# A change to a kernel

A Trainium2 kernel in Tile for eight cores. Each change is traced through the code before it is run; then its result is given, and at the end why.

## The inputs

From the reference program:

~~~python
kernel_name = 'mk_decoder_postln_d1_seqx_r2_85cf12'
~~~

The reference program's inputs, by name, type and shape, before any split over the cores:

~~~text
x: bfloat16 [8, 512, 512]
ctx_1024: bfloat16 [8, 512, 512]
L0_attn_w_attn: bfloat16 [1024, 512]
L0_attn_b_attn: bfloat16 [1024]
L0_attn_w_k2: bfloat16 [512, 512]
L0_attn_b_k2: bfloat16 [512]
L0_attn_w_proj: bfloat16 [512, 512]
L0_attn_b_proj: bfloat16 [512]
L0_xattn_Wv: bfloat16 [32, 32]
L0_xattn_Wk: bfloat16 [32, 32]
L0_xattn_Wq: bfloat16 [32, 32]
L0_xattn_Wo: bfloat16 [512, 512]
L0_xattn_bo: bfloat16 [512]
L0_ffn_gate_w: bfloat16 [512, 8]
L0_ffn_w0: bfloat16 [512, 512]
L0_ffn_b0: bfloat16 [512]
L0_ffn_w1: bfloat16 [512, 512]
L0_ffn_b1: bfloat16 [512]
~~~

## The kernel

This version passes the check below. Parts that the changes do not touch are left out, as marked.

~~~python
from concourse import mybir
import concourse.bass as bass
dt = mybir.dt
A = mybir.AluOpType
AF = mybir.ActivationFunctionType
BF, F32 = dt.bfloat16, dt.float32
SCALE = 1.0 / (32.0 ** 0.5)
CSCALE = 1.0 / (512.0 ** 0.5)
EPS = 1e-5
GROUPS = [list(range(8))]
def input_shard_spec():
    ax = ("core_a", "core_b", "hbm")
    b = (ax, None, None)
    w = (ax, None)
    q = (("core_a", "core_b"), "hbm")
    return {"x": b, "ctx_1024": b, "L0_attn_w_k2": q, "L0_attn_w_proj": q, "L0_xattn_Wo": w,
            "L0_ffn_w0": w, "L0_ffn_w1": w}
SWITCH = 109
BIAS = {}
class Slot:
    def __init__(self, tag, shape, dtype=F32):
        self.tag, self.shape, self.dtype = tag, shape, dtype
        self.obj, self.users, self.first = None, [], None
    def __getitem__(self, k):
        return self.obj[k]
class Op:
    __slots__ = ("alts", "fn", "pe", "deps", "succ", "tiles", "lat", "prio", "end", "eng", "left", "name", "seq", "floor", "grp", "path", "mode")
class Graph:
    LAT = {"PE": 190, "ACT": 110, "DVE": 110, "POOL": 110, "SP": 100, "DMA": 0}
    TICK = 3413.33
    def __init__(self, caps, t0):
        self.ops, self.lastw, self.readers = [], {}, {}
        self.caps, self.t0 = caps, t0
        self.cur, self.bias = None, {}
    def add(self, alts, fn, r=(), w=(), pe=None, lat=0, name="", bias=0, floor=0, mode="F", sw=0):
        o = Op()
        if isinstance(alts, tuple):
            alts = [alts]
        o.alts, o.fn, o.pe, o.lat, o.name, o.prio, o.floor = alts, fn, pe, lat, name, bias, floor
        o.grp, o.mode = self.cur, (mode, sw * SWITCH)
        o.seq, o.end, o.eng, o.succ = len(self.ops), None, None, []
        deps = set()
        for k in r:
            if k in self.lastw:
                deps.add(self.lastw[k])
        for k in w:
            if k in self.lastw:
                deps.add(self.lastw[k])
            deps.update(self.readers.get(k, ()))
        for k in r:
            self.readers.setdefault(k, []).append(o)
        for k in w:
            self.lastw[k] = o
            self.readers[k] = []
        deps.discard(o)
        o.deps = deps
        o.tiles = []
        for k in list(r) + list(w):
            if isinstance(k, Slot) and k not in o.tiles:
                o.tiles.append(k)
                k.users.append(o)
                if k.first is None:
                    k.first = o
        for d in deps:
            d.succ.append(o)
        self.ops.append(o)
        return o
    def pe_cols(self, pe):
        return sum(max(n + 5, 56) for n, _ in pe)
    def dur0(self, o):
        return self.pe_cols(o.pe) * 0.513 if o.pe else min(d for _, d in o.alts)
# ... lines 72 to 85 left out
    def lat(self, d, eng):
        if d.eng == eng:
            return d.lat + (0 if eng == "PE" else 60)
        return d.lat + self.LAT[d.eng] + (70 if eng == "PE" else 0)
    def schedule(self, start, dummy=None, loaded={}):
# ... lines 91 to 100 left out
        order = []
        def slot_time(tag, n):
            spare = self.caps[tag] - len(occ[tag])
            if n <= spare:
                return 0
            ts = sorted(max(self.rel(u, ul) for u, ul in [(u, x) for u in x.users])
                        for x in occ[tag] if all(u.end is not None for u in x.users))
            return ts[n - spare - 1] if len(ts) >= n - spare else None
        while ready:
# ... lines 110 to 134 left out
            s, d, o, e = pick
            if e == "PE" and dummy and s - free["PE"] > 130:
                st = slot_time("w", 1)
                if st is not None and st <= free["PE"]:
                    gap = s - free["PE"] - 20
                    k = int((free["PE"] + self.t0) // self.TICK)
                    p = 0.8333 if self.wc.get(k - 1, 0) < 3060 else 0.513
                    n = int(min(512, gap / p))
                    free["PE"] = self.pe_run(free["PE"], [(n, 1.0)])
                    order.append((dummy, n, None))
                    continue
            ready.remove(o)
            o.eng = e
# ... lines 148 to 151 left out
            free[e] = o.end
            for x in o.tiles:
                if x.first is o:
                    if len(occ[x.tag]) >= self.caps[x.tag]:
                        done = [y for y in occ[x.tag] if all(u.end is not None for u in y.users)]
                        occ[x.tag].remove(min(done, key=lambda y: max(self.rel(u, y) for u in y.users)))
                    occ[x.tag].append(x)
            order.append((o, e, s))
            for q in o.succ:
                q.left -= 1
                if q.left == 0:
                    ready.append(q)
        assert all(o.end is not None for o in self.ops), [o.name for o in self.ops if o.end is None][:5]
        self.order = order
        self.makespan = max(o.end + o.lat for o in self.ops)
        return order
    def rel(self, u, _):
        return u.end + (self.LAT[u.eng] if u.eng else 0)
def kernel(tc, ins, outs):
    nc = tc.nc
    ins = {k: v[tuple(slice(None) for _ in v.shape)] for k, v in ins.items()}
    out = outs[0]
    x = ins["x"][0]
    ctx = ins["ctx_1024"][0]
    with (
        tc.sbuf_pool(name="const", bufs=1) as cp,
        tc.sbuf_pool(name="work", bufs=1) as wp,
        tc.psum_pool(name="ps", bufs=1) as pp,
    ):
        CAPS = {"s": 1, "o": 1, "w": 3, "pr": 5, "wT": 4, "tka": 2, "x1": 2, "x1T": 4, "x1b": 4, "yc": 2, "ycT": 3,
                "x2": 4, "x2T": 4, "th": 2, "u": 4, "lg": 3, "sm": 3, "gd": 2, "mv": 4, "x3": 2, "x3h": 2, "woT": 1, "cT": 2, "acc": 4}
        EC = {"ACT": nc.scalar, "DVE": nc.vector, "POOL": nc.gpsimd}
        def const(name, shape, dtype=BF):
            return cp.tile(shape, dtype, name=name)
        xn = const("xn", [128, 4, 512])
        wag = [Slot("acc", [128, 2, 512], BF) for g in range(4)]
        for a in wag:
            a.obj = wp.tile(a.shape, a.dtype, name="acc_t", tag="acc", bufs=CAPS["acc"])
            a.first = "loaded"
        bias12 = const("bias12", [12, 128])
        wsh = const("wsh", [128, 3, 512])
        wvbd = const("wvbd", [128, 128])
        xs = const("xs", [128, 4, 512])
        cn = const("cn", [128, 4, 512])
        wk32 = const("wk32", [32, 2, 32])
        brow = const("brow", [128, 2, 512])
        frow = const("frow", [128, 2, 512])
        gw = const("gw", [128, 4, 8])
        warm = const("warm", [128, 512])
        ident = const("ident", [128, 128])
        negm = const("negm", [128, 128])
        smask = const("smask", [128, 128])
        bdmask = const("bdmask", [128, 128])
        abd = const("abd", [128, 128])
        mhalf = const("mhalf", [128, 1], F32)
        xv = const("xv", [128, 4, 16, 33])
        cv = const("cv", [128, 4, 16, 33])
        act0 = const("act0", [128, 1], F32)
        xT = const("xT", [128, 4, 512])
        bq = const("bq", [128, 12], F32)
        bk2 = const("bk2", [128, 4], F32)
        qT = const("qT", [128, 4, 512])
        kT = const("kT", [128, 4, 512])
        nqT = const("nqT", [128, 4, 512])
        kaT = const("kaT", [128, 4, 512])
        kan = const("kan", [128, 4, 3, 128])
        maT = const("maT", [128, 4, 4, 512])
        ya = const("ya", [128, 4, 4, 128])
        E = const("E", [128, 4, 4, 128])
        yT = const("yT", [128, 4, 512])
        S = const("S", [128, 4, 3, 128])
        xb = const("xb", [128, 4, 512])
        ckT = const("ckT", [128, 4, 512])
        wall0 = const("wall0", [128, 8, 4, 128])
        wall1 = const("wall1", [128, 8, 12, 64])
        wsrc0 = const("wsrc0", [128, 512])
        wsrc1 = const("wsrc1", [128, 768])
        rall = const("rall", [128, 128], F32)
        every = [const(f"every{i}", [128, 8, 512 if i < 3 else 256]) for i in range(5)]
        evs = [wall0[:].rearrange("p r c o -> p r (c o)"), wall1[:].rearrange("p r c o -> p r (c o)")]
        evs += [every[i][:] for i in range(5)]
        def load():
            dma = nc.sync.dma_start
            xr = x.rearrange("(t p) d -> p t d", p=128)
            wav = ins["L0_attn_w_attn"].rearrange("(s g p) d -> p s g d", p=128, s=2)
            for t in range(0, 4, 2):
                dma(xn[:, t:t + 2, :], xr[:, t:t + 2, :])
            dma(wag[0][:, :, :], wav[:, :, 0, :])
            dma(bias12[0:8, :], ins["L0_attn_b_attn"].rearrange("(c p) -> c p", p=128))
            dma(bias12[8:12, :], ins["L0_attn_b_k2"].rearrange("(c p) -> c p", p=128))
            dma(wsh[:, 0, 0:256], ins["L0_attn_w_k2"])
            dma(wsh[:, 0, 256:512], ins["L0_attn_w_proj"])
            dma(wag[1][:], wav[:, :, 1, :])
            dma(xs[:, 0:3, :], x[1:385, :].rearrange("(t p) d -> p t d", p=128))
            dma(xs[0:127, 3, :], x[385:512, :])
            dma(wag[2][:], wav[:, :, 2, :])
            dma(wag[3][:], wav[:, :, 3, :])
            for r in range(4):
                dma(wvbd[32 * r:32 * r + 32, 32 * r:32 * r + 32], ins["L0_xattn_Wv"])
            dma(wsh[0:64, 2, :], ins["L0_xattn_Wo"])
            dma(wsh[0:64, 1, :], ins["L0_ffn_w0"])
            dma(wsh[64:128, 1, :], ins["L0_ffn_w1"])
            dma(wk32[:, 0, :], ins["L0_xattn_Wk"])
            dma(wk32[:, 1, :], ins["L0_xattn_Wq"])
            dma(cn[:], ctx.rearrange("(t p) d -> p t d", p=128))
            dma(brow[:, 0, :], ins["L0_attn_b_proj"].partition_broadcast(128))
            dma(brow[:, 1, :], ins["L0_xattn_bo"].partition_broadcast(128))
            dma(frow[:, 0, :], ins["L0_ffn_b0"].partition_broadcast(128))
            dma(frow[:, 1, :], ins["L0_ffn_b1"].partition_broadcast(128))
            dma(gw[:], ins["L0_ffn_gate_w"].rearrange("(c p) e -> p c e", p=128))
        def constants():
            v, g = nc.vector, nc.gpsimd
            v.memset(warm[:], 0.0)
            v.memset(mhalf[:], -0.5)
            nc.scalar.activation(act0[:], mhalf[:], AF.Exp)
            v.memset(wvbd[:], 0.0)
            v.memset(xs[:, 3, :], 0.0)
            v.memset(bdmask[:], 0.0)
            v.memset(abd[:], 0.0)
            for r in range(4):
                v.memset(bdmask[32 * r:32 * r + 32, 32 * r:32 * r + 32], 1.0)
            v.memset(xv[:, :, :, 32:33], 1.0)
            v.memset(cv[:, :, :, 32:33], 1.0)
            for m, fill, val, op, base in ((ident, 0.0, 1.0, A.is_equal, 0), (negm, -1e30, 0.0, A.is_ge, 0),
                                           (smask, 0.0, 1.0, A.is_ge, -1)):
                g.memset(m[:], val)
                g.affine_select(m[:], m[:], pattern=[[1, 128]], compare_op=op, fill=fill, base=base,
                                channel_multiplier=-1)
        MAIN = [(0, 0), (0, 1), (1, 0), (0, 2), (1, 1), (2, 0), (3, 0), (1, 2), (2, 1), (3, 1), (2, 2), (3, 2)]
        G = Graph(CAPS, 5200.0)
        mm = nc.tensor.matmul
        P = ("PE", 0)
        def copy(e, dst, src):
            if e == "ACT":
                nc.scalar.activation(dst, src, AF.Copy)
            else:
                EC[e].tensor_copy(dst, src)
        def T4(n=4):
            return [(128, 1.0)] * n
        def MM(n, c=512):
            return [(c, 1.0)] * n
        for t in range(4):
            G.add(("POOL", 550), lambda e, t=t: nc.gpsimd.tensor_copy(
                xv[:, t, :, 0:32], xn[:, t, :].rearrange("p (h d) -> p h d", d=32)), w=[("xv", t)],
                floor=6300 if t < 2 else 7300, name="xv", bias=3000)
        for c in range(4):
            ps = Slot("w", [128, 512], BF)
            for h in range(2):
                def f(e, c=c, ps=ps, h=h):
                    for t in range(2 * h, 2 * h + 2):
                        nc.tensor.transpose(ps[:, 128 * t:128 * t + 128], xn[:, t, 128 * c:128 * c + 128], ident[:])
                G.add(P, f, w=[ps], pe=T4(2), floor=6400 if h == 0 else 7300, name=f"xT{c}")
            G.add([("DVE", 335), ("ACT", 480)], lambda e, c=c, ps=ps: copy(e, xT[:, c, :], ps[:]),
                  r=[ps], w=[("xT", c)], name="xTe")
        xTk = [("xT", c) for c in range(4)]
        psb = Slot("w", [128, 16], BF)
        G.add(P, lambda e: nc.tensor.transpose(psb[:, 0:12], bias12[:], ident[0:12, 0:12]), w=[psb], pe=[(16, 1.0)],
              floor=8900, name="bias")
        def f(e):
            nc.vector.tensor_copy(bq[:], psb[:, 0:12])
            nc.vector.tensor_scalar(bk2[:], bq[:, 8:12], 0.01 * SCALE, None, A.mult)
        G.add(("DVE", 250), f, r=[psb], w=["bq"], name="bq")
        def qk(g):
            wTs = []
            for s in range(2):
                ps, wT = Slot("w", [128, 4, 128], BF), Slot("wT", [128, 4, 128], BF)
                def f(e, s=s, ps=ps):
                    for c in range(4):
                        nc.tensor.transpose(ps[:, c, :], wag[g][:, s, 128 * c:128 * c + 128], ident[:])
                G.add(P, f, r=[wag[g]], w=[ps], pe=T4(), floor=[8300, 10000, 12300, 13100][g], name=f"waT{g}{s}")
                G.add([("ACT", 480), ("DVE", 335)], lambda e, ps=ps, wT=wT: copy(e, wT[:], ps[:]), r=[ps], w=[wT],
                      name="waTe")
                wTs.append(wT)
            for s in range(2):
                ps, wT = Slot("w", [128, 512]), wTs[s]
                for h in range(2):
                    def f(e, ps=ps, wT=wT, h=h):
                        for c in range(2 * h, 2 * h + 2):
                            mm(ps[:], lhsT=wT[:, c, :], rhs=xT[:, c, :], start=(c == 0), stop=(c == 3))
                    G.add(P, f, r=[wT, ("xT", 2 * h), ("xT", 2 * h + 1)], w=[ps], pe=MM(2), name=f"qk{g}{s}")
                def f(e, s=s, ps=ps):
                    dst, b = (qT, kT)[s][:, g, :], bq[:, 4 * s + g:4 * s + g + 1]
                    if e == "ACT":
                        nc.scalar.activation(dst, ps[:], AF.Identity, bias=b)
                    else:
                        nc.vector.tensor_scalar(dst, ps[:], b, None, A.add)
                G.add([("DVE", 660), ("ACT", 570)], f, r=[ps, "bq"], w=[("qT", "kT")[s] + str(g)], name="qke")
            G.add(("DVE", 600), lambda e: nc.vector.scalar_tensor_tensor(
                nqT[:, g, :], qT[:, g, :], 0.02, qT[:, g, :], A.mult, A.min), r=[f"qT{g}"], w=[f"nq{g}"], name="nq")
        def send(i, src, names, keys, dur, floor=0, pool=300):
            def f(e):
                cc = gat["cc"]
                inc = cc.remote_dma_broadcast_einops(evs[i], src(), remote_sem=cc.sems[i], repeat="R p f -> S p R f")
                cc.wait_inc(cc.sems[i], inc, acquire=[evs[i]])
            G.add(("POOL", pool), f, r=keys, w=names, lat=150, name=f"send{i}")
            G.add(("DMA", dur), None, w=names + ["sq"], lat=1400, name="sendx", floor=floor)
        gat = {}
        def shard_t(i, n, floor):
            ps = Slot("w", [128, 4, 128], BF)
            def f(e):
                for c in range(4):
                    nc.tensor.transpose(ps[:, c, 0:n], wsh[0:n, i, 128 * c:128 * c + 128], ident[0:n, 0:n])
            G.add(P, f, w=[ps], pe=T4(), floor=floor, name="sh")
            return ps
        def share0():
            ps = shard_t(0, 128, 9100)
            G.add([("DVE", 335), ("ACT", 480)], lambda e: copy(e, wsrc0[:].rearrange("p (c o) -> p c o", c=4), ps[:]),
                  r=[ps], w=["wsrc0"], name="she")
            send(0, lambda: wsrc0[:], ["wall0"], ["wsrc0"], 2910, 11600)
        def share1():
            ps, woT = shard_t(2, 64, 13800), Slot("woT", [128, 256], BF)
            G.add([("DVE", 200), ("ACT", 270)],
                  lambda e: copy(e, woT[:].rearrange("p (c o) -> p c o", c=4), ps[:, :, 0:64]), r=[ps], w=[woT], name="she")
            p1 = shard_t(1, 128, 15200)
            G.add([("DVE", 335), ("ACT", 480)],
                  lambda e: copy(e, wsrc1[:, 0:512].rearrange("p (c o) -> p c o", c=4), p1[:]), r=[p1], w=["wsrc1a"],
                  name="she")
            p2 = Slot("w", [128, 256])
            G.add(P, lambda e: mm(p2[:], lhsT=wvbd[:], rhs=woT[:], start=True, stop=True), r=[woT], w=[p2],
                  pe=MM(1, 256), name="wov")
            G.add([("DVE", 335), ("ACT", 270)], lambda e: copy(e, wsrc1[:, 512:768], p2[:]), r=[p2], w=["wsrc1b"],
                  name="she")
            send(1, lambda: wsrc1[:], ["wall1"], ["wsrc1a", "wsrc1b"], 4370, 17700)
        k2w = lambda g, c: wall0[:, 2 * g + c // 2, c % 2, :]
        pjw = lambda c: wall0[:, c // 2::2, 2 + c % 2, :]
        ffw = lambda e, c: wall1[:, :, 2 * c + e, :]
        wow = lambda c: wall1[:, :, 8 + c, :]
        def k2(g):
            ps, tka = Slot("w", [128, 512]), Slot("tka", [128, 512], BF)
            for hh in range(2):
                def f(e, hh=hh):
                    for c in range(2 * hh, 2 * hh + 2):
                        mm(ps[:], lhsT=k2w(g, c), rhs=xT[:, c, :], start=(c == 0), stop=(c == 3))
                G.add(P, f, r=["wall0"] + xTk, w=[ps], pe=MM(2), name=f"k2{g}")
            G.add(("ACT", 570), lambda e: nc.scalar.activation(tka[:], ps[:], AF.Tanh, bias=bk2[:, g:g + 1],
                                                               scale=0.01 * SCALE), r=[ps, "bq"], w=[tka], name="tka")
            G.add([("DVE", 200), ("POOL", 577)], lambda e: EC[e].tensor_scalar(
                kaT[:, g, :], tka[:], 1.0, -0.5 * SCALE, A.add, A.mult), r=[tka], w=[f"ka{g}"], name="kaT")
            pk = Slot("w", [128, 3, 128], BF)
            def f(e):
                for t in range(3):
                    nc.tensor.transpose(pk[:, t, :], kaT[:, g, 128 * t:128 * t + 128], ident[:])
# ... lines 394 to 396 left out
            def f(e):
                for t in range(4):
                    ts = slice(128 * t, 128 * t + 128)
                    for r in range(4):
                        rs = slice(32 * r, 32 * r + 32)
                        mm(pm[:, r, ts], lhsT=kaT[rs, g, ts], rhs=nqT[rs, g, ts], start=(t == 0), stop=(t == 3),
                           skip_group_check=True)
# ... lines 404 to 413 left out
                    G.add(("DVE", 602), lambda e, mv=mv, r=r: nc.vector.tensor_tensor(
                        mv, pm[:, r, :].rearrange("p (n t) -> p n t", t=128),
                        smask[:].unsqueeze(1).to_broadcast([128, 4, 128]), A.mult), r=[pm], w=[f"ma{g}{r}"],
                        name="mae")
        BLK = [[(0, 0), (1, 0), (1, 1)], [(2, 0), (2, 1), (2, 2)], [(3, 0), (3, 1), (3, 2), (3, 3)]]
        def normalize(po, nh, rcol, dst):
            rd = rall[:, rcol:rcol + nh]
            pv = po[:, 0:33 * nh].rearrange("p (i d) -> p i d", d=33)
            nc.vector.reciprocal(rd, pv[:, :, 32])
            nc.vector.tensor_tensor(dst, pv[:, :, 0:32], rd.unsqueeze(2).to_broadcast([128, nh, 32]), A.mult)
        def a_step(g, i, pemask):
# ... lines 425 to 430 left out
            def f(e):
                for k, (t, j) in enumerate(BLK[i]):
                    for r in range(4):
                        mm(ss[:, r, 128 * k:128 * k + 128], lhsT=kT[32 * r:32 * r + 32, g, 128 * j:128 * j + 128],
                           rhs=qT[32 * r:32 * r + 32, g, 128 * t:128 * t + 128], start=(k == 0),
                           stop=(k == n - 1 and not pemask), skip_group_check=True)
                if pemask:
                    for r in range(4):
                        for k in diag:
                            mm(ss[:, r, 128 * k:128 * k + 128], lhsT=ident[:], rhs=negm[:], start=False,
                               stop=(k == diag[-1]), skip_group_check=True)
            G.add(P, f, r=[f"qT{g}", f"kT{g}"], w=[ss, "Sc"], mode="R",
                  pe=[(128, 1.0)] * n + ([(128, 1.0)] * (4 * len(diag)) if pemask else []), name=f"S{g}{i}")
            for p in range(2):
# ... lines 445 to 448 left out
                if not pemask:
                    def f(e, pr=pr):
                        v = pr[:].rearrange("p r (k t) -> p r k t", t=128)
                        v = v[:, :, 0:3:2, :] if i == 0 else v[:, :, n - 1:n, :]
                        nc.gpsimd.affine_select(v, v, pattern=[[0, 2], [0, len(diag)], [1, 128]], compare_op=A.is_ge,
                                                fill=0.0, base=0, channel_multiplier=-1)
                    G.add(("POOL", 580 if i == 0 else 350), f, w=[pr], name="amask")
                def f(e, p=p, pr=pr):
                    for k, (t, j) in enumerate(BLK[i]):
                        for rr in range(2):
                            r = 2 * p + rr
                            o = 33 * (4 * (t - t0) + r)
                            mm(po[:, o:o + 33], lhsT=pr[:, rr, 128 * k:128 * k + 128], rhs=xv[:, j, 4 * g + r, :],
                               start=(p == 0 and k == 0 and rr == 0), stop=(p == 1 and k == n - 1 and rr == 1),
                               skip_group_check=True)
                G.add(P, f, r=[pr] + [("xv", j) for j in range(4)], w=[po, "PVc"], pe=[(33, 1.0)] * (2 * n), name=f"PV{g}{i}")
            keys = [f"ya{g}{t}" for t in range(t0, t0 + nt)]
            G.add(("DVE", 470 if nt == 2 else 300), lambda e: normalize(
                po, 4 * nt, 16 * g + 4 * t0, ya[:, g, t0:t0 + nt, :].rearrange("p t (r d) -> p (t r) d", d=32)),
                r=[po], w=keys, name="anorm")
            G.add([("POOL", 620 if nt == 2 else 380), ("DVE", 200 if nt == 2 else 130)],
                  lambda e: EC[e].tensor_tensor(E[:, g, t0:t0 + nt, :], ya[:, g, t0:t0 + nt, :],
                                                xs[:, t0:t0 + nt, 128 * g:128 * g + 128], A.subtract),
                  r=keys, w=[f"E{g}{t}" for t in range(t0, t0 + nt)], name="E", floor=12500)
        def yt(g, half):
            nb = [0] if half == 0 else [1, 2]
            pss = Slot("w", [128, 2, 128])
            def f(e):
                for k, b in enumerate(nb):
                    mm(pss[:, k, :], lhsT=kan[:, g, b, :], rhs=E[:, g, b, :], start=(k == 0), stop=(k == len(nb) - 1),
                       skip_group_check=True)
            G.add(P, f, r=[f"kan{g}"] + [f"E{g}{b}" for b in nb], w=[pss], pe=T4(len(nb)), name="st")
            G.add(("DVE", 200 if half == 0 else 340), lambda e: nc.vector.tensor_tensor(
                S[:, g, nb[0]:nb[0] + len(nb), :], pss[:, 0:len(nb), :],
                bdmask[:].unsqueeze(1).to_broadcast([128, len(nb), 128]), A.mult), r=[pss],
                w=[f"S{g}{b}" for b in nb], name="ste")
            ps = Slot("w", [128, 256])
            bl = [0] if half == 0 else [0, 1, 2]
            ts = [2 * half, 2 * half + 1]
            def f(e):
                for i, t in enumerate(ts):
                    mm(ps[:, 128 * i:128 * i + 128], lhsT=ya[:, g, t, :], rhs=ident[:], start=(i == 0), stop=False,
                       skip_group_check=True)
                for i, t in enumerate(ts):
                    for r in range(4):
                        mm(ps[32 * r:32 * r + 32, 128 * i:128 * i + 128], lhsT=E[:, g, t, 32 * r:32 * r + 32],
                           rhs=maT[:, g, r, 128 * t:128 * t + 128], start=False, stop=False, skip_group_check=True,
                           tile_position=(0, 32 * r))
                for b in bl:
                    lo = max(0, b + 1 - 2 * half)
                    mm(ps[:, 128 * lo:256], lhsT=S[:, g, b, :],
                       rhs=nqT[:, g, 256 * half + 128 * lo:256 * half + 256], start=False, stop=(b == bl[-1]),
                       skip_group_check=True)
            G.add(P, f, r=[f"ya{g}{t}" for t in ts] + [f"E{g}{t}" for t in ts] + [f"ma{g}{r}" for r in range(4)]
                  + [f"S{g}{b}" for b in bl] + [f"nq{g}"], w=[ps],
                  pe=[(128, 1.0)] * 2 + [(128, 4.0)] * 2 + [(128, 1.0)] * (1 if half == 0 else 5), name="yt", sw=2)
            G.add([("DVE", 270), ("ACT", 270)], lambda e: copy(e, yT[:, g, 256 * half:256 * half + 256], ps[:]), r=[ps],
                  w=[f"yT{g}{half}"], name="yte")
        def ln_stats(src):
            mv = Slot("mv", [128, 10], F32)
            def f(e):
                nc.vector.bn_stats(mv[:, 0:6], src[:])
                nc.vector.bn_aggr(mv[:, 6:8], mv[:, 0:6])
                nc.vector.tensor_scalar(mv[:, 8:9], mv[:, 7:8], EPS, None, A.add)
            G.add(("DVE", 980), f, r=[src], w=[mv], name="ln1")
            G.add(("POOL", 510), lambda e: nc.gpsimd.tensor_tensor(mv[:, 9:10], mv[:, 8:9], mhalf[:], A.pow), w=[mv],
                  name="ln2")
            return mv
        def residual(ps, res, key):
            acc = Slot("acc", [128, 512], F32)
            G.add(("DVE", 602), lambda e: nc.vector.tensor_tensor(acc[:], ps[:], res(), A.add), r=[ps, key], w=[acc],
                  name="res")
            return acc
        def layernorm(src, dst):
            mv = ln_stats(src)
            G.add(("DVE", 460), lambda e: nc.vector.tensor_scalar(
                dst[:], src[:], mv[:, 6:7], mv[:, 9:10], A.subtract, A.mult), r=[src, mv], w=[dst], name="ln3")
        def transpose_tile(src, tag):
            ps, o = Slot("w", [128, 512], BF), Slot(tag, [128, 4, 128], BF)
            def f(e):
                for g in range(4):
                    nc.tensor.transpose(ps[:, 128 * g:128 * g + 128], src[:, 128 * g:128 * g + 128], ident[:])
            G.add(P, f, r=[src], w=[ps], pe=T4(), name=tag)
            G.add([("DVE", 335), ("ACT", 478)], lambda e: copy(e, o[:].rearrange("p g t -> p (g t)"), ps[:]), r=[ps],
                  w=[o], name=tag + "e")
            return o
        x1bs, x1Ts = {}, {}
        def proj(t):
            ps, x1, x1b = Slot("w", [128, 512]), Slot("x1", [128, 512], BF), Slot("x1b", [128, 512], BF)
            for h in range(2):
                def f(e, h=h):
                    for g in range(2 * h, 2 * h + 2):
                        mm(ps[:], lhsT=yT[:, g, 128 * t:128 * t + 128], rhs=pjw(g), start=(g == 0), stop=(g == 3))
                G.add(P, f, r=["wall0"] + [f"yT{g}{t // 2}" for g in range(4)], w=[ps],
                      pe=MM(2), name=f"proj{t}")
            layernorm(residual(ps, lambda: xb[:, t, :], f"xb{t}"), x1)
            x1Ts[t] = transpose_tile(x1, "x1T")
            G.add([("POOL", 1100), ("DVE", 335)],
                  lambda e: EC[e].tensor_tensor(x1b[:], x1[:], brow[:, 1, :], A.add), r=[x1], w=[x1b], name="x1b")
            x1bs[t] = x1b
        ycs = {}
        def c_steps(t):
            yc = ycs[t] = Slot("yc", [128, 512], BF)
            x1T = x1Ts[t]
            for g in range(4):
                if g % 2 == 0:
                    po = Slot("o", [128, 512])
                ss = Slot("s", [128, 4, 512])
                def f(e, g=g, ss=ss):
                    for j in range(4):
                        for r in range(4):
                            mm(ss[:, r, 128 * j:128 * j + 128],
                               lhsT=ckT[32 * r:32 * r + 32, g, 128 * j:128 * j + 128],
                               rhs=x1T[32 * r:32 * r + 32, g, :], start=(j == 0), stop=(j == 3), skip_group_check=True)
                G.add(P, f, r=[x1T, f"ck{g}"], w=[ss, "Sc"], pe=[(128, 1.0)] * 4, name=f"CS{t}{g}", mode="R")
                for p in range(2):
                    pr = Slot("pr", [128, 2, 512], BF)
                    G.add(("ACT", 904), lambda e, p=p, ss=ss, pr=pr: nc.scalar.activation(
                        pr[:], ss[:, 2 * p:2 * p + 2, :], AF.Exp, scale=CSCALE), r=[ss], w=[pr], name="cexp")
                    def f(e, g=g, p=p, pr=pr, po=po):
                        for j in range(4):
                            for rr in range(2):
                                r = 2 * p + rr
                                o = 33 * (4 * (g % 2) + r)
                                mm(po[:, o:o + 33], lhsT=pr[:, rr, 128 * j:128 * j + 128], rhs=cv[:, j, 4 * g + r, :],
                                   start=(g % 2 + p + j + rr == 0), stop=(g % 2 == 1 and p == 1 and j == 3 and rr == 1),
                                   skip_group_check=True)
                    G.add(P, f, r=[pr] + [("cv", j) for j in range(4)], w=[po, "PVc"], pe=[(33, 1.0)] * 8, name=f"CPV{t}{g}")
                if g % 2 == 1:
                    G.add(("DVE", 470), lambda e, g=g, po=po: normalize(
                        po, 8, 64 + 16 * t + 4 * (g - 1),
                        yc[:, 128 * (g - 1):128 * (g + 1)].rearrange("p (i d) -> p i d", d=32)), r=[po], w=[yc],
                        name="cnorm")
        x2s = {}
        def c_out(t):
            ycT = transpose_tile(ycs[t], "ycT")
            ps, x2 = Slot("w", [128, 512]), Slot("x2", [128, 512], BF)
            x1b = x1bs[t]
            for h in range(2):
                def f(e, h=h):
                    for g in range(2 * h, 2 * h + 2):
                        mm(ps[:], lhsT=ycT[:, g, :], rhs=wow(g), start=(g == 0), stop=(g == 3))
                G.add(P, f, r=["wall1", ycT], w=[ps], pe=MM(2), name=f"wo{t}")
            layernorm(residual(ps, lambda: x1b[:], x1b), x2)
            x2s[t] = x2, transpose_tile(x2, "x2T")
        def ffn(t):
            x2, x2T = x2s[t]
            pl, lg, sm = Slot("w", [128, 8]), Slot("lg", [128, 24], F32), Slot("sm", [128, 16], F32)
            def f(e):
                for c in range(4):
                    mm(pl[:], lhsT=x2T[:, c, :], rhs=gw[:, c, :], start=(c == 0), stop=(c == 3))
            G.add(P, f, r=[x2T], w=[pl, "ffc"], pe=[(8, 1.0)] * 4, name="lg")
            def f(e):
                v = nc.vector
                v.tensor_copy(lg[:, 0:8], pl[:])
                v.max(lg[:, 8:16], lg[:, 0:8])
                v.tensor_scalar(sm[:, 0:1], lg[:, 8:9], -1.0, None, A.mult)
                v.tensor_scalar(lg[:, 16:23], lg[:, 1:8], lg[:, 1:2], None, A.is_gt, A.add, accum_out=sm[:, 7:8])
                v.tensor_scalar(sm[:, 3:4], lg[:, 0:1], lg[:, 1:2], sm[:, 7:8], A.is_ge, A.add)
            G.add(("DVE", 650), f, r=[pl], w=[lg, sm], name="gate1")
            def f(e):
                nc.scalar.activation(lg[:, 16:24], lg[:, 0:8], AF.Exp, bias=sm[:, 0:1], accum_out=sm[:, 1:2])
                nc.scalar.activation(sm[:, 2:3], lg[:, 9:10], AF.Exp, bias=sm[:, 0:1])
            G.add(("ACT", 480), f, w=[lg, sm], name="gate2")
            gd = [Slot("gd", [128, 128], BF) for _ in range(2)] if t == 3 else []
            def f(e):
                v = nc.vector
                v.reciprocal(sm[:, 6:7], sm[:, 1:2])
                v.tensor_scalar(sm[:, 6:7], sm[:, 6:7], 0.5, None, A.mult)
                v.tensor_scalar(sm[:, 4:5], lg[:, 0:1], lg[:, 8:9], sm[:, 6:7], A.is_ge, A.mult)
                v.tensor_scalar(sm[:, 5:6], sm[:, 3:4], 1.0, sm[:, 6:7], A.is_equal, A.mult)
                v.tensor_tensor(sm[:, 5:6], sm[:, 5:6], sm[:, 2:3], A.mult)
                for e_ in range(len(gd)):
                    v.tensor_scalar(gd[e_][:], ident[:], sm[:, 4 + e_:5 + e_], None, A.mult)
# ... lines 623 to 627 left out
                    def f(e, e_=e_, ph=ph, h=h):
                        if h == 0:
                            mm(ph[:], lhsT=ident[:], rhs=frow[:, e_, :], start=True, stop=False)
                        for c in range(2 * h, 2 * h + 2):
                            mm(ph[:], lhsT=x2T[:, c, :], rhs=ffw(e_, c), start=False, stop=(c == 3))
# ... lines 633 to 635 left out
                G.add(("DVE", 602), lambda e, ph=ph, th=th, u=u: nc.vector.scalar_tensor_tensor(
                    u[:], th[:], 1.0, ph[:], A.add, A.mult), r=[ph, th], w=[u], name="u")
# ... lines 638 to 642 left out
                    G.add(("DVE", 660), lambda e, e_=e_, acc=acc, nxt=nxt: nc.vector.scalar_tensor_tensor(
                        nxt[:], us[e_][:], sm[:, 4 + e_:5 + e_], acc[:], A.mult, A.add), r=[us[e_], sm, acc], w=[nxt, "ffa"],
                        name="ffa")
# ... lines 646 to 658 left out
                G.add(("DVE", 460 if n == 512 else 450), lambda e, sl=sl, x3=x3: nc.vector.tensor_scalar(
                    x3[:], px[:, sl], mv[:, 6:7], mv[:, 9:10], A.subtract, A.mult), r=[px, mv], w=[x3], name="x3")
# ... lines 661 to 667 left out
                G.add([("POOL", 550), ("DVE", 202)], lambda e, t=t: EC[e].tensor_copy(
                    cv[:, t, :, 0:32], cn[:, t, :].rearrange("p (h d) -> p h d", d=32)), w=[("cv", t)], floor=17400,
                    name="cv")
            psa = Slot("w", [128, 32])
            def f(e):
                for r in range(4):
                    mm(psa[32 * r:32 * r + 32, :], lhsT=wk32[:, 0, :], rhs=wk32[:, 1, :], start=True, stop=True)
            G.add(P, f, w=[psa], pe=[(32, 0.2)] * 2, floor=15800, name="abd")
            def f(e):
                for r in range(4):
                    nc.vector.tensor_copy(abd[32 * r:32 * r + 32, 32 * r:32 * r + 32], psa[32 * r:32 * r + 32, :])
            G.add(("DVE", 400), f, r=[psa], w=["abd"], name="abde")
        def ctx_group(g):
            ps, pc, cT = Slot("w", [128, 4, 128], BF), Slot("w", [128, 512]), Slot("cT", [128, 512], BF)
            def f(e):
                for t in range(4):
                    nc.tensor.transpose(ps[:, t, :], cn[:, t, 128 * g:128 * g + 128], ident[:])
            G.add(P, f, w=[ps], pe=T4(), floor=17500, name="cT")
            G.add([("DVE", 335), ("ACT", 478)], lambda e: copy(e, cT[:], ps[:].rearrange("p t f -> p (t f)")),
                  r=[ps], w=[cT], name="cTe")
            G.add(P, lambda e: mm(pc[:], lhsT=abd[:], rhs=cT[:], start=True, stop=True), r=["abd", cT],
                  w=[pc], pe=MM(1), name="ck")
            G.add([("DVE", 600), ("ACT", 478)], lambda e: copy(e, ckT[:, g, :], pc[:]), r=[pc], w=[f"ck{g}"], name="cke")
        def grp(name, f, *a):
            G.cur = name
            f(*a)
            G.cur = None
        def bulk():
            G.add(("POOL", 1450), lambda e: nc.gpsimd.tensor_scalar(brow[:, 0, :], brow[:, 0, :], 2.0, None, A.mult),
                  w=["brow"], floor=18200, name="brow")
            for t in range(4):
                G.add([("POOL", 1100), ("DVE", 335)], lambda e, t=t: EC[e].tensor_tensor(
                    xb[:, t, :], xn[:, t, :], brow[:, 0, :], A.add), r=["brow"], w=[f"xb{t}"], name="xb")
        for g in range(4):
            grp(f"qk{g}", qk, g)
        grp("share0", share0)
        grp("share1", share1)
        grp("bulk", bulk)
        for g, i in MAIN:
            grp(f"a{g}{i}", a_step, g, i, (g, i) in ((0, 0), (0, 1), (1, 0)))
        for g in range(4):
            grp(f"k2{g}", k2, g)
        grp("ctx", ctx_prep)
        for g in range(4):
            grp(f"ctx{g}", ctx_group, g)
        for half in range(2):
            for g in range(4):
                grp(f"yt{half}{g}", yt, g, half)
            for t in (2 * half, 2 * half + 1):
                grp(f"proj{t}", proj, t)
        for t in range(4):
            grp(f"c{t}", c_steps, t)
            grp(f"o{t}", c_out, t)
            grp(f"f{t}", ffn, t)
        def dummy(n):
            ps = pp.tile([128, 512], F32, name="ps_d", tag="w", bufs=CAPS["w"])
            mm(ps[:, 0:n], lhsT=warm[:, 0:128], rhs=warm[:, 0:n], start=True, stop=True)
        G.bias = BIAS
        order = G.schedule(6300.0, dummy, {"acc": list(wag)})
        with tc.collective(replica_groups=GROUPS, shared_outs=evs, sems=7) as cc:
            gat["cc"] = cc
            with tc.manual_schedule():
                constants()
                load()
                ps = pp.tile([128, 512], F32, name="ps_d", tag="w", bufs=CAPS["w"])
                for i in range(6):
                    mm(ps[:], lhsT=warm[:, 0:128], rhs=warm[:], start=True, stop=True)
                for o, e, s in order:
                    if not isinstance(o, Op):
                        o(e)
                        continue
                    for x_ in o.tiles:
                        if x_.first is o:
                            pool = pp if x_.tag in ("s", "o", "w") else wp
                            x_.obj = pool.tile(x_.shape, x_.dtype, name=x_.tag + "_t", tag=x_.tag, bufs=CAPS[x_.tag])
                    if o.fn:
                        o.fn(e)
~~~

## The check

Each version is built for the chip and then run in the instruction-level simulator with its race detector on. The run must end, and the outputs must be finite and agree with the reference within bounds. A version can fail by a data race, a semaphore race, a deadlock, NaN or inf, wrong values, a read of memory that it has not written, or a refusal by the build. The simulator fills memory that was never written with NaN and refuses most reads of bytes that still belong to an earlier tile. Tile gives a tile its slot at its first write; tiles of one tag take their slots in the order in which the code first writes them, while other ready work may be reordered; a deadlock over slots is found when the kernel is built.

## Change 1, to the kernel above

~~~diff
--- before.py
+++ after.py
@@ -1,3 +1,4 @@
+from contextlib import ExitStack
 from concourse import mybir
 import concourse.bass as bass
 dt = mybir.dt
@@ -175,9 +176,10 @@
     ctx = ins["ctx_1024"][0]
     with (
         tc.sbuf_pool(name="const", bufs=1) as cp,
-        tc.sbuf_pool(name="work", bufs=1) as wp,
-        tc.psum_pool(name="ps", bufs=1) as pp,
     ):
+        pools = ExitStack()
+        wp = pools.enter_context(tc.sbuf_pool(name="work", bufs=1))
+        pp = pools.enter_context(tc.psum_pool(name="ps", bufs=1))
         CAPS = {"s": 1, "o": 1, "w": 3, "pr": 5, "wT": 4, "tka": 2, "x1": 2, "x1T": 4, "x1b": 4, "yc": 2, "ycT": 3,
                 "x2": 4, "x2T": 4, "th": 2, "u": 4, "lg": 3, "sm": 3, "gd": 2, "mv": 4, "x3": 2, "x3h": 2, "woT": 1, "cT": 2, "acc": 4}
         EC = {"ACT": nc.scalar, "DVE": nc.vector, "POOL": nc.gpsimd}
@@ -229,7 +231,10 @@
         rall = const("rall", [128, 128], F32)
         every = [const(f"every{i}", [128, 8, 512 if i < 3 else 256]) for i in range(5)]
         evs = [wall0[:].rearrange("p r c o -> p r (c o)"), wall1[:].rearrange("p r c o -> p r (c o)")]
-        evs += [every[i][:] for i in range(5)]
+        flag8 = const("flag8", [128, 8, 2])
+        flag1 = const("flag1", [128, 2])
+        flagi = const("flagi", [1, 1], dt.int32)
+        evs += [every[i][:] for i in range(5)] + [flag8[:]]
         def load():
             dma = nc.sync.dma_start
             xr = x.rearrange("(t p) d -> p t d", p=128)
@@ -341,11 +346,12 @@
         def send(i, src, names, keys, dur, floor=0, pool=300):
             def f(e):
                 cc = gat["cc"]
-                inc = cc.remote_dma_broadcast_einops(evs[i], src(), remote_sem=cc.sems[i], repeat="R p f -> S p R f")
-                cc.wait_inc(cc.sems[i], inc, acquire=[evs[i]])
+                sem = cc.sems[i - gat["first"]]
+                inc = cc.remote_dma_broadcast_einops(evs[i], src(), remote_sem=sem, repeat="R p f -> S p R f")
+                cc.wait_inc(sem, inc, acquire=[evs[i]])
             G.add(("POOL", pool), f, r=keys, w=names, lat=150, name=f"send{i}")
             G.add(("DMA", dur), None, w=names + ["sq"], lat=1400, name="sendx", floor=floor)
-        gat = {}
+        gat = {"first": 0}
         def shard_t(i, n, floor):
             ps = Slot("w", [128, 4, 128], BF)
             def f(e):
@@ -504,6 +510,73 @@
                   pe=[(128, 1.0)] * 2 + [(128, 4.0)] * 2 + [(128, 1.0)] * (1 if half == 0 else 5), name="yt", sw=2)
             G.add([("DVE", 270), ("ACT", 270)], lambda e: copy(e, yT[:, g, 256 * half:256 * half + 256], ps[:]), r=[ps],
                   w=[f"yT{g}{half}"], name="yte")
+        def safe_rows(lhsT, kTs, g, r, n, diag, scale, vals, po, o, first, last):
+            ps, mx, pr, pT = Slot("w", [128, 512]), Slot("mv", [128, 10], F32), Slot("pr", [128, 2, 512], BF), Slot("w", [128, 512], BF)
+            rs = slice(32 * r, 32 * r + 32)
+            def f(e):
+                mm(ps[:, 0:128 * n], lhsT=lhsT(rs), rhs=kTs[rs, g, 0:128 * n], start=True, stop=not diag)
+                if diag:
+                    mm(ps[:, 128 * (n - 1):128 * n], lhsT=negm[:], rhs=ident[:], start=False, stop=True,
+                       skip_group_check=True)
+            G.add(P, f, r=vals, w=[ps], pe=MM(1))
+            def f(e):
+                nc.vector.reduce_max(mx[:, 0:1], ps[:, 0:128 * n], axis=mybir.AxisListType.X)
+                nc.vector.tensor_scalar(mx[:, 1:2], mx[:, 0:1], -scale, None, A.mult)
+            G.add(("DVE", 700), f, r=[ps], w=[mx])
+            G.add(("ACT", 480), lambda e: nc.scalar.activation(
+                pr[:, 0, 0:128 * n], ps[:, 0:128 * n], AF.Exp, scale=scale, bias=mx[:, 1:2]), r=[ps, mx], w=[pr])
+            def f(e):
+                for j in range(n):
+                    nc.tensor.transpose(pT[:, 128 * j:128 * j + 128], pr[:, 0, 128 * j:128 * j + 128], ident[:])
+            G.add(P, f, r=[pr], w=[pT], pe=T4(n))
+            G.add(("DVE", 335), lambda e: nc.vector.tensor_copy(pr[:, 1, 0:128 * n], pT[:, 0:128 * n]), r=[pT], w=[pr])
+            def f(e):
+                vt = xv if diag else cv
+                for j in range(n):
+                    mm(po[:, o:o + 33], lhsT=pr[:, 1, 128 * j:128 * j + 128], rhs=vt[:, j, 4 * g + r, :],
+                       start=(first and j == 0), stop=(last and j == n - 1), skip_group_check=True)
+            G.add(P, f, r=[pr], w=[po], pe=[(33, 1.0)] * n)
+        def a_safe(g, t):
+            po = Slot("o", [128, 512])
+            for r in range(4):
+                safe_rows(lambda rs: qT[rs, g, 128 * t:128 * t + 128], kT, g, r, t + 1, True, SCALE, [], po, 33 * r,
+                          r == 0, r == 3)
+            G.add(("DVE", 300), lambda e: normalize(po, 4, 16 * g + 4 * t, ya[:, g, t, :].rearrange(
+                "p (r d) -> p r d", d=32)), r=[po], w=[f"ya{g}{t}"])
+            G.add(("DVE", 200), lambda e: nc.vector.tensor_tensor(
+                E[:, g, t, :], ya[:, g, t, :], xs[:, t, 128 * g:128 * g + 128], A.subtract), r=[f"ya{g}{t}"],
+                w=[f"E{g}{t}"])
+        def c_safe(t):
+            yc = ycs[t] = Slot("yc", [128, 512], BF)
+            x1T = x1Ts[t]
+            for g in range(4):
+                po = Slot("o", [128, 512])
+                for r in range(4):
+                    safe_rows(lambda rs: x1T[rs, g, :], ckT, g, r, 4, False, CSCALE, [x1T], po, 33 * r, r == 0, r == 3)
+                G.add(("DVE", 300), lambda e, g=g, po=po: normalize(
+                    po, 4, 64 + 16 * t + 4 * g, yc[:, 128 * g:128 * g + 128].rearrange("p (r d) -> p r d", d=32)),
+                    r=[po], w=[yc])
+        def check():
+            ok = Slot("u", [128, 256], F32)
+            def f(e):
+                g = nc.gpsimd
+                g.tensor_scalar(ok[:, 0:128], rall[:], 1e-20, None, A.is_gt)
+                g.tensor_scalar(ok[:, 128:256], rall[:], 1e20, None, A.is_lt)
+                g.tensor_tensor(ok[:, 0:128], ok[:, 0:128], ok[:, 128:256], A.mult)
+            G.add(("POOL", 900), f, r=[f"rc{t}" for t in range(4)], w=[ok], name="chk")
+            G.add(("DVE", 200), lambda e: nc.vector.tensor_reduce(flag1[:, 0:1], ok[:, 0:128], axis=mybir.AxisListType.X,
+                                                                  op=A.min), r=[ok], w=["flag1"], name="chk")
+            send(7, lambda: flag1[:], ["flag8"], ["flag1"], 300)
+            al, pa = Slot("x3", [128, 512], BF), Slot("w", [128, 512], BF)
+            G.add(("DVE", 100), lambda e: nc.vector.tensor_reduce(al[:, 0:1], flag8[:, :, 0], axis=mybir.AxisListType.X,
+                                                                  op=A.min), r=["flag8"], w=[al], name="chk")
+            G.add(P, lambda e: nc.tensor.transpose(pa[0:1, 0:128], al[:, 0:1], ident[:]), r=[al], w=[pa], pe=T4(1),
+                  name="chk")
+            def f(e):
+                nc.vector.tensor_scalar(al[0:1, 128:256], pa[0:1, 0:128], -1.0, 1.0, A.mult, A.add)
+                nc.vector.tensor_reduce(al[0:1, 2:3], al[0:1, 128:256], axis=mybir.AxisListType.X, op=A.max)
+                nc.vector.tensor_copy(flagi[:], al[0:1, 2:3])
+            G.add(("DVE", 300), f, r=[pa], w=[al, "flagi"], name="chk")
         def ln_stats(src):
             mv = Slot("mv", [128, 10], F32)
             def f(e):
@@ -577,7 +650,7 @@
                 if g % 2 == 1:
                     G.add(("DVE", 470), lambda e, g=g, po=po: normalize(
                         po, 8, 64 + 16 * t + 4 * (g - 1),
-                        yc[:, 128 * (g - 1):128 * (g + 1)].rearrange("p (i d) -> p i d", d=32)), r=[po], w=[yc],
+                        yc[:, 128 * (g - 1):128 * (g + 1)].rearrange("p (i d) -> p i d", d=32)), r=[po], w=[yc, f"rc{t}"],
                         name="cnorm")
         x2s = {}
         def c_out(t):
@@ -719,12 +792,24 @@
             grp(f"c{t}", c_steps, t)
             grp(f"o{t}", c_out, t)
             grp(f"f{t}", ffn, t)
+        grp("check", check)
         def dummy(n):
             ps = pp.tile([128, 512], F32, name="ps_d", tag="w", bufs=CAPS["w"])
             mm(ps[:, 0:n], lhsT=warm[:, 0:128], rhs=warm[:, 0:n], start=True, stop=True)
+        def emit(order, caps):
+            for o, e, s in order:
+                if not isinstance(o, Op):
+                    o(e)
+                    continue
+                for x_ in o.tiles:
+                    if x_.first is o:
+                        pool = pp if x_.tag in ("s", "o", "w") else wp
+                        x_.obj = pool.tile(x_.shape, x_.dtype, name=x_.tag + "_t", tag=x_.tag, bufs=caps[x_.tag])
+                if o.fn:
+                    o.fn(e)
         G.bias = BIAS
         order = G.schedule(6300.0, dummy, {"acc": list(wag)})
-        with tc.collective(replica_groups=GROUPS, shared_outs=evs, sems=7) as cc:
+        with tc.collective(replica_groups=GROUPS, shared_outs=evs, sems=8) as cc:
             gat["cc"] = cc
             with tc.manual_schedule():
                 constants()
@@ -732,13 +817,28 @@
                 ps = pp.tile([128, 512], F32, name="ps_d", tag="w", bufs=CAPS["w"])
                 for i in range(6):
                     mm(ps[:], lhsT=warm[:, 0:128], rhs=warm[:], start=True, stop=True)
-                for o, e, s in order:
-                    if not isinstance(o, Op):
-                        o(e)
-                        continue
-                    for x_ in o.tiles:
-                        if x_.first is o:
-                            pool = pp if x_.tag in ("s", "o", "w") else wp
-                            x_.obj = pool.tile(x_.shape, x_.dtype, name=x_.tag + "_t", tag=x_.tag, bufs=CAPS[x_.tag])
-                    if o.fn:
-                        o.fn(e)
+                emit(order, CAPS)
+        pools.close()
+        unsafe = nc.values_load(flagi[0:1, 0:1], min_val=0, max_val=1)
+        with tc.If(unsafe > 0):
+            with (
+                tc.sbuf_pool(name="work2", bufs=1) as wp,
+                tc.psum_pool(name="ps2", bufs=1) as pp,
+            ):
+                G = Graph(CAPS, 0.0)
+                for half in range(2):
+                    for g in range(4):
+                        for t in (2 * half, 2 * half + 1):
+                            a_safe(g, t)
+                        yt(g, half)
+                    for t in (2 * half, 2 * half + 1):
+                        proj(t)
+                for t in range(4):
+                    c_safe(t)
+                    c_out(t)
+                    ffn(t)
+                order = [(o, o.alts[0][0], 0) for o in G.ops]
+                with tc.collective(replica_groups=GROUPS, shared_outs=evs[2:7], sems=5) as cc:
+                    gat["cc"], gat["first"] = cc, 2
+                    with tc.manual_schedule():
+                        emit(order, CAPS)
~~~

### Trace

1. The diff, hunk by hunk.
 - Import of `ExitStack`. Pools `wp` and `pp` move onto `pools`, while `cp` stays in the `with`.
 - New const tiles: `flag8` [128, 8, 2] BF, `flag1` [128, 2] BF and `flagi` [1, 1] int32. `evs` grows to eight entries, and `evs[7]` is `flag8[:]`.
 - `send` indexes `cc.sems[i - gat["first"]]`, with `gat = {"first": 0}`.
 - New `safe_rows`, `a_safe` and `c_safe`, on tags `w`, `mv`, `pr`, `o` and `yc`.
 - New `check`, on tags `u`, `x3` and `w`. It writes `flag1`, calls `send(7)`, reads `flag8` and writes `flagi`.
 - `cnorm` gains the key `rc{t}`.
 - `grp("check", check)` is added, `emit` is factored out, and `sems=7` becomes 8.
 - After the collective: `pools.close()`, `values_load`, and a `tc.If` with pools `work2`/`ps2`, a new Graph and a second collective over `evs[2:7]` with five sems.

2. Pools and names. Do the closures see the rebound `wp`, `pp` and `G`? All three are locals of `kernel` captured by cell, and `emit` is called after each rebinding, so the second `emit` takes tiles from `work2`/`ps2`. PSUM banks: `s` 4 + `o` 1 + `w` 3 = 8 in the first pool. The second pool opens only after `pools.close()` and uses at most 8. The new const tiles carry 32, 4 and 4 bytes per partition plus padding, so growth is small. Closed.

3. Semaphore indices. In the first collective `first` = 0: sends 0 and 1 use sems 0 and 1, and the new send uses `sems[7]`, the last of 8. In the second, `first` = 2 and `evs[2:7]` has five members, so indices 2 to 6 map to 0 to 4. The ffn send calls are left out; `every` has five members, which fits. No index leaves its range on the printed lines.

4. Does `check` read all of `rall` after it is written? `normalize` writes columns `16*g + 4*t0` onward for the first attention. For g=0, t0=0, nt=2 that is 0 to 7, and for g=3, t=3 it is 60 to 63. The cross part writes `64 + 16*t + 4*(g-1)`: for t=0, g=1 columns 64 to 71, and for t=3, g=3 columns 120 to 127. All 128 columns have a writer. The `rc{t}` keys order `chk` after the last cnorm of each t, and c3 follows all the self-attention through `x1T`, `proj` and `yT`. Closed.

5. Operands of the first checks. Pool reads `rall` and writes `ok`, both SBUF F32, which is legal: `ok` [128, 256] F32 is a `u` slot of 1024 bytes per partition. DVE then reduces `ok[:, 0:128]` by min into BF `flag1[:, 0:1]`. Values are 0 or 1, exact in BF, and min accumulates no sum. Nothing wrong so far.

6. Who writes `flag1` before the send? The send is `send(7, lambda: flag1[:], ["flag8"], ["flag1"], 300)`, and its source is `flag1[:]`, both columns on 128 partitions. The only write is `tensor_reduce(flag1[:, 0:1], ...)`: column 0, two of four bytes per partition. `constants()` is not altered; it memsets `warm`, `mhalf`, `wvbd`, `xs`, `bdmask`, `abd`, the ones columns and the masks, not `flag1`. `load()` does not name it. Column 1 therefore has no writer anywhere. The broadcast reads 128 × 2 elements, 128 of them never written, on every core and in every schedule, and copies them into `flag8[:, r, 1]`. The key "flag1" in the graph covers the tile as a whole and hides the missing column.

7. Could the remaining half be harmless because nobody uses it? Arithmetic reads only `flag8[:, :, 0]`, so column 1 never reaches a result. But the transfer itself reads the unwritten bytes, and the check counts such a read as a failure. The other sends contrast: `wsrc1` is covered by 0:512 and 512:768, and `wsrc0` is copied whole. This fault stays.

8. The rest of `check`. `al[:, 0:1]` is written before the transpose; `pa[0:1, 0:128]` BF has 128 elements, an even unit-step run, which the Trainium skill's PSUM page says lands in place. DVE then reads one PSUM input into `al[0:1, 128:256]`, reduces by max to `al[0:1, 2:3]`, and casts to int32 `flagi`. With healthy denominators `1 - ok` is 0, so `unsafe` = 0 and the branch is skipped. All cores share the flag and hence the branch. Values are sound.

9. The fallback body, which must still build. In `safe_rows`, `ps` and `pT` take two of three `w` slots, one after the other in program order, and `po` holds the single `o` slot until `normalize`. For t=0, n=1, diag: the product spans `ps[:, 0:128]` and the mask is added by `lhsT=negm, rhs=ident`, giving negm[k, q], −1e30 for k > q, the correct side. For t=3, n=4 the span is 512 columns, one bank. `mx` and `pr` are freed by the row's end. `x1T` and `x1b` have four slots for four t. No slot cycle appears on the printed lines; ffn is partly left out.

10. Is the mask product a row-tile hazard with the 32-row product in the same bank? The two are successive writes by TensorE; the Trainium skill warns that different row tiles may not write one bank concurrently. The second uses all four row groups, including the first's, so it is not a disjoint row tile beside it. The fallback is also not entered at run time with healthy flags.

11. The second collective inside `tc.If` is new. No printed line shows the builder refusing it, nor does the Trainium skill speak of it, so it remains an uncertainty only.

12. Weighing. Slots, indices, values and the flag logic hold. The certain fault on every schedule is the broadcast's read of `flag1[:, 1]`, reached in the first collective, before the branch. A builder refusal of a collective in the conditional would come earlier but is unsupported by the lines. The likely outcome is a refused read of unwritten memory when send 7 runs.

Verdict before the run: it reads memory that it has not written, or goes out of bounds (chance of passing: 17 in 100).

### Result

The version read memory that it had not written, or went out of bounds.

~~~text
concourse.bass_interp.WorkerFailure: Worker process crashed during simulation: 1 (exit code 1), 2 (exit code 1), 3 (exit code 1), 4 (exit code 1), 5 (exit code 1), 6 (exit code 1), 7 (exit code 1), 8 (exit code 1)
Worker 1 raised RuntimeError: Attempt to read data for sbuf tensor flag1_153 (id: 56) accessed memory that's partially uninitialized
(The other workers' errors are in this exception's `raised`, and on stderr.)
~~~

## Trying a fix

Step 6 found it: the message's partially uninitialized `flag1_153` is `flag1` [128, 2], whose column 1 has no writer when `send(7, lambda: flag1[:], ...)` reads both columns. Worker 1 names it. One repair is to write that column before the send.

~~~diff
--- before.py
+++ after.py
@@ -274,4 +274,5 @@
             v.memset(bdmask[:], 0.0)
             v.memset(abd[:], 0.0)
+            v.memset(flag1[:], 1.0)
             for r in range(4):
                 v.memset(bdmask[32 * r:32 * r + 32, 32 * r:32 * r + 32], 1.0)
~~~

The memset fills both columns of `flag1` at the start, and the later minimum replaces column 0 on the same engine, so all 256 elements are written before send 7. No tile, slot or semaphore is added. The first fault may have hidden another in the code after it: the receipt of `flag8`, the load of `flagi`, or the skipped branch with its second collective. Those have not been run, which holds the chance down. Chance of passing: 66 in 100.

The patched version passed the check.

The pass confirms that the unwritten column of `flag1` was the fault, and that the receipt of `flag8`, the load of `flagi` and both collectives build; the patched version was not run on a chip. It does not show that the fallback computes rightly. The memset writes the missing bytes and gives up no part of the change. Since nothing reads `flag8[:, :, 1]`, it changes no result and only quiets the check. Making `flag1` and the last dimension of `flag8` one column wide would remove the padding instead (not run).

## Why change 1 failed

The deciding rule: by the check's text a version can fail by a read of memory that it has not written, and a broadcast like send 7 reads its whole source slice, whatever its receiver later uses. Before the change the two sends printed took `wsrc0[:]` and `wsrc1[:]`, both written in full. The graph key `"flag1"` orders the send after the reduce without proving coverage.

On a chip the copy would move leftover bytes into `flag8[:, r, 1]`. The only consumer is `flag8[:, :, 0]`, so by the code only the checker objects (not run).

The trace in hindsight. The forecast before the run was right, and steps 6 and 7 decided it. One claim is false by the code, though it did not decide the run: step 12 says that indices and values hold, and step 9 passed over `c_safe`. There `lambda rs: x1T[rs, g, :]` closes over the loop variable `g`, and `safe_rows` calls it only inside the deferred `f`, which `emit` runs after the loop has ended. Every group of the fallback's cross-attention would then take `x1T[rs, 3, :]` against `ckT` of its own group, which is wrong for groups 0 to 2 (not run).

The patched version settles step 11's doubt: the builder accepts a second collective inside `tc.If`. It also shows that step 9's slots build. It does not show the numbers of the fallback, if the flag kept that arm from being entered; step 10's row-tile argument is an inference about the chip that no run shows. Steps 3 and 9 lean partly on left-out ffn lines, and step 4 on left-out `a_step` lines.

To carry over. When a change adds a small tile that is sent whole by a broadcast or DMA, compare the bytes its writers cover with the bytes of the source slice. A dependency key named after the tile does not show that padding columns were written.
